# A change to a kernel

A Trainium2 kernel in raw Bass. Each change is traced through the code before it is run; then its result is given, and at the end why.

## The inputs

From the reference program:

~~~python
kernel_name = 'mk_hybrid_d1_jaxref_r8_364c13'
~~~

The reference program's inputs, by name, type and shape:

~~~text
L0_attn_a_x: float32 [4, 512, 512]
L0_attn_a_w1: float32 [512, 512]
L0_attn_a_w2: float32 [512, 512]
L0_attn_a_b2: float32 [512]
L0_attn_a_sparse_mask: float32 [512, 512]
L0_attn_b_Wqkv: float32 [512, 384]
L0_attn_b_bqkv: float32 [384]
L0_attn_b_Wo: float32 [128, 512]
L0_attn_b_bo: float32 [512]
L0_ffn_weight: float32 [512, 512]
L0_ffn_bias: float32 [512]
L0_ffn_centroids: float32 [64, 512]
L0_ffn_assignments: int32 [512]
~~~

## The kernel

This version passes the check below. Parts that the changes do not touch are left out, as marked.

~~~python
from contextlib import ExitStack
import concourse.bass as bass
from concourse import mybir
F32 = mybir.dt.float32
F32R = mybir.dt.float32r
I32 = mybir.dt.int32
ALU = mybir.AluOpType
ACT = mybir.ActivationFunctionType
AX = mybir.AxisListType
P = 128
NB, S, D = 4, 512, 512
TPB = S // P
NT = NB * TPB
KC = D // P
DH = D // 4
NC = 64
EPS = 1e-5
THRESHOLD = 0.01
INV_TEMPERATURE = 10.0
SCALE = float(DH) ** -0.5
T_BANKS = 4
M_BANKS = 4
WARM = 6
FREED_BY_VECTOR = ("attn", "q", "k", "pv", "wo")
def schedule():
    o = []
    dense = []
    def step(*s):
        kind, what, b, t = s
        lag = 6 if dense and dense[0][0] == "dn2" and len(dense) > 2 else 1
        if kind == "M" and len(dense) > lag:
            o.append(("bias_f",) + dense.pop(0))
        while kind in ("blend", "masked") and any(d[1:] == (b, t) for d in dense):
            o.append(("bias_f",) + dense.pop(0))
        o.append(s)
        if kind == "M" and what in ("dn2", "dn4"):
            dense.append(s[1:])
    def transposed(what, b, t):
        step("T", what, b, t)
        step("lo", what, b, t)
    def residual(what, stage, b, t):
        step(what, "", b, t)
        step("stats", stage, b, t)
        if stage == 3 or t == TPB - 1:
            step("rstd", stage, b, t)
    for c in range(KC):
        step("w2", "", 0, c)
        step("w1", "", 0, c)
        step("M", "attn", 0, c)
    for t in range(TPB):
        step("stats", 1, 0, t)
        step("rstd", 1, 0, t)
    step("norm", 1, 0, 0)
    step("norm", 1, 0, 1)
    step("mask_attn", "", 0, 0)
    step("T", "x1", 0, 0)
    step("norm", 1, 0, 2)
    step("mask_attn", "", 0, 1)
# ... lines 59 to 109 left out
    for b in range(1, NB):
        for t in range(TPB):
# ... lines 112 to 121 left out
                    step("stats", 2, b, t - 1)
            step("scaled", "", b, t)
            if b == 1:
                step("stats", 2, 0, t)
            elif t == 0:
                step("M", "cl2", b - 1, 0)
            elif t == 1:
                step("T", "tc2", b - 1, 0)
                step("logit2", "", b - 1, 0)
            elif t == 2:
                step("prob2", "", b - 1, 0)
        if b == 1:
            step("rstd", 2, 0, TPB - 1)
            step("onehot", "", 0, 0)
        if b == NB - 1:
            break
        for t in range(TPB):
            step("M", "dn2", b - 1, t)
            if t < 2:
                step("stats", 1, b + 1, 2 * t)
                step("stats", 1, b + 1, 2 * t + 1)
                if t == 1:
                    step("rstd", 1, b + 1, TPB - 1)
            if b == 1 and t == 0:
                step("M", "cl2", 0, 0)
            if t == 0:
                step("x1", "", b, TPB - 1)
            if b == 1 and t == 1:
                step("T", "tc2", 0, 0)
                step("logit2", "", 0, 0)
            step("T", "x2", b, t)
            step("lo", "x2", b, t)
            step("split_x", "", b + 1, t)
            if b == 1 and t == 2:
                step("prob2", "", 0, 0)
            if t >= 2:
                step("stats", 2, b, 2 * t - 4)
                step("stats", 2, b, 2 * t - 3)
        step("rstd", 2, b, TPB - 1)
    b = NB - 1
    step("T", "x2", b, 0)
    step("T", "x2", b, 1)
    step("x1", "", b, TPB - 1)
    step("lo", "x2", b, 0)
    step("lo", "x2", b, 1)
    step("M", "dn2", b - 1, 0)
    step("T", "x2", b, 2)
    step("T", "x2", b, 3)
    step("lo", "x2", b, 2)
    step("lo", "x2", b, 3)
    step("stats", 2, b, TPB - 1)
    step("rstd", 2, b, TPB - 1)
    last_batch_clusters(step, 2)
    residual("x2", 3, 0, 0)
    residual("x2", 3, 0, 1)
    step("norm", 3, 0, 0)
    residual("x2", 3, 0, 2)
    step("norm", 3, 0, 1)
    step("M", "dn2", b, TPB - 1)
    step("T", "x3", 0, 0)
    residual("x2", 3, 0, 3)
    step("norm", 3, 0, 2)
    step("T", "x3", 0, 1)
    step("lo", "x3", 0, 0)
    step("norm", 3, 0, 3)
    step("lo", "x3", 0, 1)
    step("T", "x3", 0, 2)
    step("rows", "", 0, 0)
    step("early", "q", 0, 0)
    step("early", "k", 0, 0)
    step("T", "x3", 0, 3)
    step("lo", "x3", 0, 2)
    step("early", "v", 0, 0)
    step("lo", "x3", 0, 3)
    blends = [("blend", 4, *divmod(n, TPB)) for n in range(NT - TPB)]
    for b in range(NB):
        step("M", "q", b, 0)
        if b:
            residual("x3", 4, b - 1, TPB - 1)
            transposed("x4", b - 1, 0)
        step("M", "k", b, 0)
        step("lo_q", "", b, 0)
        if b:
            transposed("x4", b - 1, 1)
        step("M", "v", b, 0)
        step("lo_k", "", b, 0)
        if b + 1 < NB:
            for t in range(TPB):
                step("bias_o", "", b, t)
                step("masked", "x2", b + 1, t)
            while b == 0 and dense:
                o.append(("bias_f",) + dense.pop(0))
        else:
            for t in range(TPB):
                step("bias_o", "", b, t)
        if b:
            transposed("x4", b - 1, 2)
            transposed("x4", b - 1, 3)
        for t in range(TPB):
            step("M", "sc", b, t)
            if t == 0:
                step("T", "v", b, 0)
            step("exp", "", b, t)
            if t == 0:
                step("lo", "v", b, 0)
        fill = [("dn4", b - 1, t) for t in range(TPB - 1)] if b else [("dn2", NB - 2, 2), ("dn2", NB - 2, 3)]
        if b == NB - 1:
            fill = fill[:2]
        if b:
            step("M", "cl4", b - 1, 0)
        if b + 1 < NB:
            residual("x2", 3, b + 1, 0)
        if b >= 2:
            for blend in blends[(b - 2) * TPB:(b - 2) * TPB + 2]:
                step(*blend)
        step("T", "p", b, 0)
        if len(fill) > 1:
            step("M", *fill.pop(0))
        step("lo", "p", b, 0)
        if b >= 2:
            for blend in blends[(b - 2) * TPB + 2:(b - 1) * TPB]:
                step(*blend)
        if b and b < NB - 1:
            step("T", "tc4", b - 1, 0)
            step("logit4", "", b - 1, 0)
        if b + 1 < NB:
            residual("x2", 3, b + 1, 1)
        step("T", "p", b, 1)
        if b + 1 < NB:
            step("norm", 3, b + 1, 0)
        if len(fill) > 1:
            step("M", *fill.pop(0))
        step("lo", "p", b, 1)
        step("T", "p", b, 2)
        step("T", "p", b, 3)
        step("lo", "p", b, 2)
        step("lo", "p", b, 3)
        if b + 1 < NB:
            step("norm", 3, b + 1, 1)
            residual("x2", 3, b + 1, 2)
            residual("x2", 3, b + 1, TPB - 1)
        else:
            step("T", "tc4", b - 1, 0)
            step("logit4", "", b - 1, 0)
            step("prob4", "", b - 1, 0)
        step("M" if b < NB - 1 else "early", *fill.pop(0))
        if b + 1 < NB:
            step("T", "x3", b + 1, 0)
            step("norm", 3, b + 1, 2)
            step("lo", "x3", b + 1, 0)
        step("M", "pv", b, 0)
        if b + 1 < NB:
            step("T", "x3", b + 1, 1)
            step("T", "x3", b + 1, 2)
            step("norm", 3, b + 1, TPB - 1)
            if b:
                step("M", "dn4", b - 1, TPB - 1)
        else:
            step("M", "dn4", b - 1, 1)
        step("lo_o", "", b, 0)
        if b + 1 < NB:
            step("lo", "x3", b + 1, 1)
            step("lo", "x3", b + 1, 2)
        if b and b < NB - 1:
            step("T", "x3", b + 1, TPB - 1)
            step("prob4", "", b - 1, 0)
        for t in range(TPB):
            step("M", "wo", b, t)
            if b == 0 and t == 0:
                step("T", "x3", b + 1, TPB - 1)
        if b + 1 < NB:
            step("lo", "x3", b + 1, TPB - 1)
        for t in range(TPB - 1):
            residual("x3", 4, b, t)
    b = NB - 1
    step("M", "dn4", b - 1, 2)
    step("T", "x4", b, 0)
    residual("x3", 4, b, TPB - 1)
    step("T", "x4", b, 1)
    step("lo", "x4", b, 0)
    step("lo", "x4", b, 1)
    step("M", "dn4", b - 1, 3)
    step("T", "x4", b, 2)
    step("T", "x4", b, 3)
    for blend in blends[2 * TPB:2 * TPB + 1]:
        step(*blend)
    step("lo", "x4", b, 2)
    step("lo", "x4", b, 3)
    for blend in blends[2 * TPB + 1:2 * TPB + 3]:
        step(*blend)
    last_batch_clusters(step, 4)
    step("M", "dn4", b, TPB - 1)
    step("blend", 4, b, 0)
    for n in range(NT):
        if n in (NT - 6, NT - 4, NT - 2):
            step("blend", 4, b, (n - NT + 8) // 2)
        step("out", "", *divmod(n, TPB))
    return o
def last_batch_clusters(step, stage):
    b, dense = NB - 1, f"dn{stage}"
    step("early", f"cl{stage}", b, 0)
    step("M", f"cl{stage}", b, 0)
    if stage == 2:
        step("M", dense, b - 1, 1)
    step("T", f"tc{stage}", b, 0)
    step(f"logit{stage}", "", b, 0)
    if stage == 4:
        step("blend", 4, b - 1, TPB - 1)
    else:
        for t in range(TPB):
            step("blend", 2, 0, t)
    step("M", dense, b, 0)
    step("M", dense, b, 1)
    if stage == 2:
        step("M", dense, b, 2)
    step(f"prob{stage}", "", b, 0)
    step(f"best{stage}", "", 0, 0)
    step(f"mask{stage}", "", 0, 0)
    if stage == 4:
        step("M", dense, b, 2)
def program(nc, x_d, xt_d, w1_d, w2t_d, b2_d, sparse_d, wqkv_d, bqkv_d, wo_d, bo_d, ffn_d, fb_d, cen_d,
            assign_d, out_d):
    STEPS = schedule()
    T_AT = {}
    M_AT = {}
    for s in STEPS:
# ... lines 348 to 351 left out
        if s[0] in ("mask2", "mask4"):
            M_AT[s[0], 0, 0] = len(M_AT)
        if s[0] == "M":
            M_AT[s[1:]] = len(M_AT)
    M_JOBS = list(M_AT)
    STAT_AT = {s[1:]: n for n, s in enumerate([s for s in STEPS if s[0] == "stats"])}
    RSTD_AT = {s[1:]: n for n, s in enumerate([s for s in STEPS if s[0] == "rstd"])}
    MASK_AT = {s[1:]: n for n, s in enumerate([s for s in STEPS if s[0] == "masked"])}
    BIAS_F_AT = {s[1:]: n for n, s in enumerate([s for s in STEPS if s[0] == "bias_f"])}
    BLEND_AT = {s[1:]: n for n, s in enumerate([s for s in STEPS if s[0] == "blend"])}
    BIAS_AT = {s[2:]: n for n, s in enumerate([s for s in STEPS if s[0] == "bias_o"])}
    NORM_AT = {s[1:]: n for n, s in enumerate([s for s in STEPS if s[0] == "norm"])}
    HI_JOBS = [j for j in T_AT if j[0] not in ("tc2", "tc4", "colmean", "best2", "best4")]
    HI_AT = {j: n for n, j in enumerate(HI_JOBS)}
    SOFT = [(s[0][-1], s[2]) for s in STEPS if s[0] in ("logit2", "logit4")]
# ... lines 367 to 370 left out
    with ctx:
        def sb(name, shape, dt=F32):
            return ctx.enter_context(nc.sbuf_tensor(name, shape, dt))
        def sem(name):
            return ctx.enter_context(nc.semaphore(name))
        x_tok = sb("x_tok", [P, NT, D])
        y_tok = sb("y_tok", [P, NT, D])
# ... lines 378 to 417 left out
        cl = sb("cl", [P, TPB, NC])
        ce = sb("ce", [P, TPB, NC])
        best = sb("best", [P, TPB, NC])
# ... lines 421 to 426 left out
        rows = sb("rows", [P, D])
# ... lines 428 to 431 left out
        bias_f = sb("bias_f", [P, D])
# ... lines 433 to 439 left out
        mv = sb("mv", [P, 4 * NT, 2])
        rstd = sb("rstd", [P, 4 * NT])
        nbias = sb("nbias", [P, 4 * NT])
# ... lines 443 to 451 left out
        t_bank = [ctx.enter_context(nc.psum_tensor(f"t_bank{i}", [P, 512], F32)) for i in range(T_BANKS)]
        m_bank = [ctx.enter_context(nc.psum_tensor(f"m_bank{i}", [P, 512], F32)) for i in range(M_BANKS)]
# ... lines 454 to 463 left out
        m_done = sem("m_done")
# ... lines 465 to 468 left out
        rstd_done = sem("rstd_done")
# ... lines 470 to 492 left out
        y_masked = sem("y_masked")
# ... lines 494 to 497 left out
        rows_done = sem("rows_done")
        blended = sem("blended")
        queries_done = sem("queries_done")
        best_done = sem("best_done")
        onehot_done = sem("onehot_done")
        chain = sem("chain")
        pchain = sem("pchain")
        stored = sem("stored")
        def m_freed(m):
            if M_JOBS[m][0] == "mask2":
                return rows_done, 1
            if M_JOBS[m][0] == "y1":
                return x1_done, M_JOBS[m][1] * TPB + M_JOBS[m][2] + 1
            dve = M_JOBS[m][0] in FREED_BY_VECTOR
            n = sum((j[0] in FREED_BY_VECTOR) == dve and j[0] not in ("y1", "mask2", "mask4") for j in M_JOBS[:m + 1])
            return (m_dve if dve else m_act), n
        def rstd_ready(engine, stage, b, t):
            engine.wait_ge(rstd_done, RSTD_AT[(stage, b, t) if (stage, b, t) in RSTD_AT else (stage, b, TPB - 1)] + 1)
        def feat(tensor, t):
            return tensor[:, :, t * P:(t + 1) * P]
        def clustered_in(b):
            return (odd_hi, odd_lo) if b == NB - 1 else (even_hi, even_lo)
        def f32(ap):
            return ap.bitcast(F32)
# ... lines 522 to 534 left out
        def bank_view(what, bank):
            if what == "cen":
                return bank[:, 0:KC * NC].rearrange("p (k c) -> p k c", k=KC)
            if what in ("ffn", "v"):
                return bank[:, :]
            return bank[:, :].rearrange("p (k c) -> p k c", k=KC)
        block = ctx.enter_context(nc.Block())
        @block.sync
        def _(sp):
            rows_of = lambda d: d.rearrange("(c p) n -> p c n", p=P)
            def load_x(b):
                sp.dma_start(x_tok[:, b * TPB:(b + 1) * TPB, :], rows_of(x_d[b])).then_inc(ld[f"x{b}"], 16)
            def load_xt(b):
                sp.dma_start(xt_raw[b % 2][:, :, :], rows_of(xt_d[b])).then_inc(ld[f"xt{b}"], 16)
            for c in range(KC):
                rows_c = slice(c * P, (c + 1) * P)
                sp.dma_start(w2_raw[:, c, :], w2t_d[rows_c, :]).then_inc(ld_w2[c], 16)
                sp.dma_start(w1_raw[:, c, :], w1_d[rows_c, :]).then_inc(ld_w1[c], 16)
            for h in range(2):
                sp.dma_start(x_tok[:, 2 * h:2 * h + 2, :], rows_of(x_d[0][2 * h * P:(2 * h + 2) * P, :])).then_inc(ld_x0[h], 16)
            sp.dma_start(sparse, rows_of(sparse_d)).then_inc(ld["sparse"], 16)
            sp.dma_start(b2[:, :], b2_d.rearrange("(a n) -> a n", a=1).broadcast_to([P, D])).then_inc(ld["b2"], 16)
            sp.dma_start(cen_raw, cen_d).then_inc(ld["cen"], 16)
            sp.dma_start(ffn_raw[:, :, :], rows_of(ffn_d)).then_inc(ld["ffn"], 16)
            load_x(1)
            sp.wait_ge(t_done, T_AT["x1", 0, TPB - 1] + 1)
            load_xt(1)
            sp.dma_start(bias_f[:, :], fb_d.rearrange("(a n) -> a n", a=1).broadcast_to([P, D])).then_inc(ld["bias_f"], 16)
            load_x(2)
            sp.dma_start(bqkv[:, :], bqkv_d.rearrange("(j p) -> p j", p=P),
                          allow_slow_non_contiguous=True).then_inc(ld["small"], 16)
            sp.dma_start(assign, assign_d.rearrange("(a n) -> a n", a=1).broadcast_to([P, D])).then_inc(ld["small"], 16)
            sp.wait_ge(t_done, T_AT["ffn", 0, KC - 1] + 1)
            load_xt(2)
            load_x(3)
            sp.wait_ge(attn_split, KC)
            sp.dma_start(wo_raw, wo_d).then_inc(ld["wo"], 16)
            sp.dma_start(wqkv_raw, rows_of(wqkv_d)).then_inc(ld["wqkv"], 16)
            sp.dma_start(bo[:, :], bo_d.rearrange("(a n) -> a n", a=1).broadcast_to([P, D])).then_inc(ld["bias"], 16)
            sp.wait_ge(x_split, TPB)
            load_xt(3)
            outs = [b * TPB + t for kind, _, b, t in STEPS if kind == "out"]
            for at, n in enumerate(outs):
                sp.wait_ge(out_done, at + 1)
                sp.dma_start(out_d[n // TPB, (n % TPB) * P:(n % TPB + 1) * P, :], x_tok[:, n, :]).then_inc(stored, 16)
            sp.wait_ge(stored, 16 * NT)
        @block.gpsimd
        def _(pool):
            pchained = [0]
            def link(ins):
                pchained[0] += 1
                ins.then_inc(pchain, 1)
                pool.wait_ge(pchain, pchained[0])
            pool.memset(ident[:, :], 0.0).then_inc(pchain, 1)
            pchained[0] += 1
            pool.wait_ge(pchain, 1)
            pool.affine_select(out=ident[:, :], in_=ident[:, :], compare_op=ALU.not_equal, fill=1.0,
                               base=0, pattern=[[-1, P]], channel_multiplier=1).then_inc(consts, 1)
            pool.memset(half[:, :], -0.5).then_inc(consts, 1)
            pool.memset(mean_of[:, :], 1.0 / D).then_inc(consts, 1)
            pool.memset(f32(csel[:, :]), 0.0).then_inc(consts, 1)
            pool.memset(best[:, :, :], 0.0).then_inc(consts, 1)
            pool.iota(cluster[:, :], pattern=[[0, 1]], base=0, channel_multiplier=1,
                      allow_small_or_imprecise_dtypes=True).then_inc(consts, 1)
# ... lines 599 to 610 left out
                    pool.tensor_copy(hi, raw).then_inc(late_split, 1)
                else:
                    pool.tensor_tensor(lo, raw, f32(hi), ALU.subtract).then_inc(late_split, 1)
            for kind, what, b, t in STEPS:
                n = b * TPB + t
                if kind == "rstd":
                    single = (what, b, 0) in RSTD_AT
                    i = (what - 1) * NT + (n if single else b * TPB)
                    k = 1 if single else TPB
                    pool.wait_ge(stats_done, STAT_AT[what, b, t] + 1)
                    link(pool.tensor_scalar(ve[:, i:i + k], mv[:, i:i + k, 1], EPS, None, ALU.add))
                    ins = pool.tensor_tensor(rstd[:, i:i + k], ve[:, i:i + k], half[:, 0:k], ALU.pow)
                    if single:
                        link(ins)
                        ins = pool.tensor_scalar(nbias[:, i:i + 1], mv[:, i, 0:1], rstd[:, i:i + 1], -1.0, ALU.mult,
                                                 ALU.mult)
                    ins.then_inc(rstd_done, 1)
                elif kind == "stats":
                    pass
                elif kind == "scaled" and b >= 2:
                    for _ in range(2):
                        if pieces:
                            split_late(*pieces.pop(0))
                elif kind == "split_x":
                    pool.wait_ge(x_hi_done, n - TPB + 1)
# ... lines 636 to 641 left out
                elif kind == "center_f":
                    pool.wait_ge(f_stats, t + 1)
                    pool.tensor_scalar(fmean[:, t:t + 1], fmv[:, t, 0:1], -1.0, None, ALU.mult).then_inc(f_means, 1)
                elif kind == "center_c":
                    pool.wait_ge(f_stats, KC + 1)
                    pool.tensor_scalar(fmean[0:NC, KC:KC + 1], fmv[0:NC, KC, 0:1], -INV_TEMPERATURE, None,
                                       ALU.mult).then_inc(f_means, 1)
                elif kind == "bias_f":
                    if BIAS_F_AT[what, b, t] == 0:
                        pool.wait_ge(ld["bias_f"], 16)
                    pool.wait_ge(*m_freed(M_AT[what, b, t]))
                    pool.tensor_tensor(y_tok[:, n, :], y_tok[:, n, :], bias_f[:, :], ALU.add).then_inc(biased, 1)
                elif kind == "masked" and (what, b, t) in MASK_AT:
                    pool.wait_ge(rows_done, 1)
                    pool.wait_ge(biased, BIAS_F_AT["dn2", b, t] + 1)
                    pool.tensor_tensor(y_tok[:, n, :], y_tok[:, n, :], rows[:, :], ALU.mult).then_inc(y_masked, 1)
                elif kind == "bias_o":
                    pool.wait_ge(norm_done, NORM_AT[3, b, t] + 1)
                    if n == 0:
                        pool.wait_ge(ld["bias"], 16)
                    pool.tensor_tensor(x_tok[:, n, :], x_tok[:, n, :], bo[:, :], ALU.add).then_inc(bo_added, 1)
        @block.scalar
        def _(act):
            for kind, what, b, t in STEPS:
                n = b * TPB + t
                if kind == "w2":
                    act.wait_ge(ld_w2[t], 16)
                    act.activation(w2t_hi[:, t, :], w2_raw[:, t, :], ACT.Copy).then_inc(w2_hi_done, 1)
                elif kind == "w1":
                    act.wait_ge(ld_w1[t], 16)
                    act.activation(w1_hi[:, t, :], w1_raw[:, t, :], ACT.Copy).then_inc(w1_hi_done, 1)
                elif kind == "norm":
                    i = (what - 1) * NT + n
# ... lines 675 to 677 left out
                    elif what == 3 and t == 0:
                        act.wait_ge(x_split, NT - TPB)
                    act.activation(xn_odd[:, t, :], x_tok[:, n, :], ACT.Identity, bias=nbias[:, i:i + 1],
                                   scale=rstd[:, i:i + 1]).then_inc(norm_done, 1)
                elif kind == "T" and (what, b, t) in HI_AT:
                    j = T_AT[what, b, t]
                    act.wait_ge(t_done, j + 1)
                    if what == "x2" and b == NB - 1:
                        act.wait_ge(m_done, M_AT["y1", b, t] + 1)
                    elif what == "x2":
                        act.wait_ge(m_done, (max(M_AT["dn2", b - 1, t], M_AT["cl2", b - 1, 0]) if b
                                             else M_AT["y1", 0, TPB - 1]) + 1)
                    elif what == "x3":
# ... lines 691 to 716 left out
                elif kind == "split_raw":
                    act.wait_ge(*m_freed(M_AT["attn", 0, t]))
                    if t == KC - 1:
                        act.wait_ge(m_done, M_AT["attn", 0, KC - 1] + 1)
                    act.activation(raw_hi[:, t, :], attn_f[:, t, :], ACT.Copy).then_inc(raw_hi_done, 1)
                elif kind == "split_attn":
                    act.wait_ge(attn_centered, t + 1)
                    act.activation(attn_hi[:, t, :], attn_f[:, t, :], ACT.Copy).then_inc(attn_hi_done, 1)
                elif kind == "M" and what not in ("attn", "y1", "wo"):
                    m = M_AT[what, b, t]
                    bank = m_bank[m % M_BANKS]
                    if what != "sc":
                        act.wait_ge(m_done, m + 1)
                    if what in ("dn2", "dn4"):
                        if what == "dn4":
# ... lines 732 to 736 left out
                        elif n == NT - 2:
                            act.wait_ge(x1_done, NT)
                        stage = int(what[-1])
                        i = (stage - 1) * NT + n
                        rstd_ready(act, stage, b, t)
                        act.activation(y_tok[:, n, :], bank[:, :], ACT.Identity,
                                       scale=rstd[:, i:i + 1]).then_inc(m_act, 1)
                    elif what in ("cl2", "cl4"):
                        if what == "cl2" and b:
                            act.wait_ge(t_done, T_AT["tc2", b - 1, 0] + 1)
                        if what == "cl4":
                            act.wait_ge(t_done, (T_AT["tc4", b - 1, 0] if b else T_AT["tc2", NB - 1, 0]) + 1)
                        act.activation(lg[:, :], bank[:, :], ACT.Copy).then_inc(m_act, 1)
                    elif what in ("q", "k"):
                        if b:
                            act.wait_ge(m_done, M_AT["sc", b - 1, TPB - 1] + 1)
                        j = "qk".index(what)
                        if b == 0 and what == "q":
# ... lines 755 to 763 left out
                    elif what == "pv":
                        if b:
                            act.wait_ge(m_done, M_AT["wo", b - 1, TPB - 1] + 1)
                        act.activation(o_hi, bank[:, :], ACT.Copy).then_inc(m_hi, 1)
                elif kind == "exp":
                    m = M_AT["sc", b, t]
# ... lines 770 to 775 left out
                    act.wait_ge(c_shift, SOFT.index((kind[-1], b)) + 1)
                    i = (int(kind[-1]) - 1) * NT + b * TPB
                    for k in range(TPB):
                        ins = act.activation(ce[:, k, :], cl[:, k, :], ACT.Exp, bias=ncmx[:, k:k + 1],
                                             scale=rstd[:, i + k:i + k + 1])
                    ins.then_inc(c_exp, 1)
                elif kind == "rows":
                    m = M_AT["mask2", 0, 0]
                    act.wait_ge(x2_done, TPB)
                    act.activation(rows[:, :], m_bank[m % M_BANKS][:, :], ACT.Copy).then_inc(rows_done, 1)
        @block.vector
        def _(dve):
            chained = [0]
            def link(ins):
                chained[0] += 1
                ins.then_inc(chain, 1)
                dve.wait_ge(chain, chained[0])
            for kind, what, b, t in STEPS:
# ... lines 794 to 803 left out
                elif kind == "stats":
# ... lines 805 to 816 left out
                    link(dve.bn_stats(st[:, at % 2, :], x_tok[:, n, :]))
                    dve.bn_aggr(mv[:, i, :], st[:, at % 2, :]).then_inc(stats_done, 1)
                elif kind == "w1":
                    dve.wait_ge(w1_hi_done, t + 1)
                    dve.tensor_tensor(w1_lo[:, t, :], w1_raw[:, t, :], f32(w1_hi[:, t, :]),
                                      ALU.subtract).then_inc(w1_split, 1)
                elif kind == "mask_attn":
                    m = M_AT["attn", 0, t]
                    if t == 0:
                        dve.wait_ge(ld["sparse"], 16)
                    dve.wait_ge(m_done, m + 1)
                    dve.tensor_tensor(attn_f[:, t, :], m_bank[m % M_BANKS][:, :], sparse[:, t, :],
                                      ALU.mult).then_inc(m_dve, 1)
                elif kind == "split_raw":
                    dve.wait_ge(raw_hi_done, t + 1)
# ... lines 832 to 854 left out
                elif kind == "scaled":
                    dve.wait_ge(m_done, M_AT["y1", b, t] + 1)
                    bank = m_bank[M_AT["y1", b, t] % M_BANKS][:, :]
                    if n == 0:
# ... lines 859 to 861 left out
                    else:
                        rstd_ready(dve, 1, b, t)
                        dve.scalar_tensor_tensor(out=bank, in0=bank, scalar=rstd[:, n:n + 1], in1=b2[:, :],
                                                 op0=ALU.mult, op1=ALU.add).then_inc(biased_1, 1)
                elif kind == "x1":
                    dve.wait_ge(gelu_done, n + 1)
                    dve.tensor_tensor(x_tok[:, n, :], x_tok[:, n, :], m_bank[M_AT["y1", b, t] % M_BANKS][:, :],
                                      ALU.add).then_inc(x1_done, 1)
                elif kind == "blend":
                    dve.wait_ge(biased, BIAS_F_AT["dn%d" % what, b, t] + 1)
                    dve.wait_ge(queries_done, SOFT.index((str(what), b)) + 1)
                    dve.scalar_tensor_tensor(out=y_tok[:, n, :], in0=y_tok[:, n, :],
                                             scalar=qsel[:, what // 2 - 1, n:n + 1], in1=x_tok[:, n, :],
                                             op0=ALU.mult, op1=ALU.add).then_inc(blended, 1)
                elif kind == "out" or kind == "x2" and b == 0:
                    m = M_AT["mask2" if kind == "x2" else "mask4", 0, 0]
                    dve.wait_ge(m_done, m + 1)
                    dve.wait_ge(blended, BLEND_AT[2 if kind == "x2" else 4, b, t] + 1)
                    ins = dve.copy_predicated(x_tok[:, n, :], m_bank[m % M_BANKS][:, :].bitcast(I32), y_tok[:, n, :])
                    ins.then_inc(out_done if kind == "out" else x2_done, 1)
                elif kind == "x2":
                    dve.wait_ge(y_masked, MASK_AT[kind, b, t] + 1)
                    dve.scalar_tensor_tensor(out=x_tok[:, n, :], in0=y_tok[:, n, :], scalar=qsel[:, 0, n:n + 1],
                                             in1=x_tok[:, n, :], op0=ALU.mult, op1=ALU.add).then_inc(x2_done, 1)
                elif kind in ("lo_q", "lo_k"):
                    c = ("lo_q", "lo_k").index(kind)
# ... lines 888 to 892 left out
                elif kind == "lo_o":
# ... lines 894 to 896 left out
                    dve.wait_ge(m_hi, 3 * b + 3)
                    dve.tensor_tensor(o_lo, m_bank[m % M_BANKS][:, :], f32(o_hi), ALU.subtract).then_inc(m_dve, 1)
                elif kind == "exp":
                    m = M_AT["sc", b, t]
                    dve.wait_ge(m_done, m + 1)
                    link(dve.tensor_reduce(out=mx[:, n:n + 1], in_=m_bank[m % M_BANKS][:, :], op=ALU.max, axis=AX.X))
                    dve.tensor_scalar(nmx[:, n:n + 1], mx[:, n:n + 1], -SCALE, None, ALU.mult).then_inc(max_done, 1)
                elif kind == "x3":
                    m = M_AT["wo", b, t]
                    dve.wait_ge(m_done, m + 1)
                    dve.wait_ge(bo_added, BIAS_AT[b, t] + 1)
                    dve.scalar_tensor_tensor(out=x_tok[:, n, :], in0=m_bank[m % M_BANKS][:, :],
                                             scalar=rden[:, n:n + 1], in1=x_tok[:, n, :],
                                             op0=ALU.mult, op1=ALU.add).then_inc(m_dve, 1)
                elif kind in ("logit2", "logit4"):
                    tc = T_AT["tc" + kind[-1], b, 0]
# ... lines 913 to 915 left out
                    if at:
                        dve.wait_ge(c_exp, at)
                    dve.tensor_reduce(out=cl[:, :, :], in_=bank, op=ALU.add, axis=AX.X).then_inc(t_free, 1)
                    dve.wait_ge(t_free, tc + 1)
                    link(dve.tensor_reduce(out=cmx[:, :], in_=cl[:, :, :], op=ALU.max, axis=AX.X))
                    i = (int(kind[-1]) - 1) * NT + b * TPB
                    rstd_ready(dve, int(kind[-1]), b, TPB - 1)
                    dve.scalar_tensor_tensor(out=ncmx[:, :], in0=cmx[:, :], scalar=-1.0, in1=rstd[:, i:i + TPB],
                                             op0=ALU.mult, op1=ALU.mult).then_inc(c_shift, 1)
                elif kind in ("prob2", "prob4"):
                    at = SOFT.index((kind[-1], b))
# ... lines 927 to 953 left out
            def products(bank, pairs, first=True, last=True):
                count = 3 * len(pairs)
                n = 0
                for (a_hi, a_lo), (w_hi, w_lo) in pairs:
                    for a, w in ((a_hi, w_hi), (a_lo, w_hi), (a_hi, w_lo)):
                        ins = pe.matmul(bank, a, w, start=(first and n == 0), stop=(last and n == count - 1))
                        n += 1
                return ins
            def t_free_for(j):
                if j >= T_BANKS:
                    pe.wait_ge(t_free, j - T_BANKS + 1)
                return t_bank[j % T_BANKS]
            def m_free_for(m):
                if m >= M_BANKS:
                    pe.wait_ge(*m_freed(m - M_BANKS))
                return m_bank[m % M_BANKS][:, :]
            def split_ready(what, b, t):
                pe.wait_ge(t_free, T_AT[what, b, t] + 1)
            def columns_of(kind, what, b):
                if kind == "early":
                    return slice(0, S // 2)
                return slice(S // 2 if ("early", what, b, 0) in STEPS else 0, S)
            def chunks_of(kind, what, b, t):
                if kind == "early":
                    return range(KC // 2)
                return range(KC // 2 if ("early", what, b, t) in STEPS else 0, KC)
# ... lines 980 to 1091 left out
                            split_ready("x3", b, tiles - 1)
# ... lines 1093 to 1121 left out
_INS = ["L0_attn_a_x", "L0_attn_a_xt", "L0_attn_a_w1", "L0_attn_a_w2", "L0_attn_a_b2", "L0_attn_a_sparse_mask", "L0_attn_b_Wqkv",
        "L0_attn_b_bqkv", "L0_attn_b_Wo", "L0_attn_b_bo", "L0_ffn_weight", "L0_ffn_bias", "L0_ffn_centroids",
        "L0_ffn_assignments"]
def kernel(**inputs):
# ... lines 1126 to 1131 left out
    for name in _INS:
        a = np.ascontiguousarray(layouts[name] if name in layouts else inputs[name])
        arrays[f"in_{name}"] = a
        args.append(nc.dram_tensor(f"in_{name}", a.shape, mybir.dt.from_np(a.dtype), kind="ExternalInput").ap())
    out = nc.dram_tensor("out", (NB, S, D), F32, kind="ExternalOutput").ap()
# ... lines 1137 to 1140 left out
~~~

## The check

Each version is built for the chip and then run in the instruction-level simulator with its race detector on. The run must end, and the outputs must be finite and agree with the reference within bounds. A version can fail by a data race, a semaphore race, a deadlock, NaN or inf, wrong values, a read of memory that it has not written, or a refusal by the build. The simulator fills memory that was never written with NaN and refuses most reads of bytes that still belong to an earlier tile.

## Change 1, to the kernel above

~~~diff
--- before.py
+++ after.py
@@ -41,15 +41,15 @@
     def residual(what, stage, b, t):
         step(what, "", b, t)
         step("stats", stage, b, t)
-        if stage == 3 or t == TPB - 1:
-            step("rstd", stage, b, t)
+        step("rstd", stage, b, t)
     for c in range(KC):
         step("w2", "", 0, c)
         step("w1", "", 0, c)
         step("M", "attn", 0, c)
     for t in range(TPB):
         step("stats", 1, 0, t)
-        step("rstd", 1, 0, t)
+        if t % 2:
+            step("rstd", 1, 0, t)
     step("norm", 1, 0, 0)
     step("norm", 1, 0, 1)
     step("mask_attn", "", 0, 0)
@@ -125,16 +125,22 @@
                 step("stats", 2, 0, t)
             elif t == 0:
                 step("M", "cl2", b - 1, 0)
+                step("stats", 2, b - 1, 0)
+                step("stats", 2, b - 1, 1)
             elif t == 1:
+                step("stats", 2, b - 1, 2)
+                step("stats", 2, b - 1, 3)
+                step("rstd", 2, b - 1, TPB - 1)
+            elif t == 2:
                 step("T", "tc2", b - 1, 0)
                 step("logit2", "", b - 1, 0)
-            elif t == 2:
-                step("prob2", "", b - 1, 0)
         if b == 1:
             step("rstd", 2, 0, TPB - 1)
             step("onehot", "", 0, 0)
         if b == NB - 1:
             break
+        if b > 1:
+            step("prob2", "", b - 1, 0)
         for t in range(TPB):
             step("M", "dn2", b - 1, t)
             if t < 2:
@@ -142,22 +148,23 @@
                 step("stats", 1, b + 1, 2 * t + 1)
                 if t == 1:
                     step("rstd", 1, b + 1, TPB - 1)
-            if b == 1 and t == 0:
-                step("M", "cl2", 0, 0)
             if t == 0:
                 step("x1", "", b, TPB - 1)
+            if b == 1 and t == 0:
+                continue
             if b == 1 and t == 1:
+                step("M", "cl2", 0, 0)
+                step("T", "x2", b, 0)
+                step("lo", "x2", b, 0)
+                step("split_x", "", b + 1, 0)
+            if b == 1 and t == 2:
                 step("T", "tc2", 0, 0)
                 step("logit2", "", 0, 0)
             step("T", "x2", b, t)
             step("lo", "x2", b, t)
             step("split_x", "", b + 1, t)
-            if b == 1 and t == 2:
-                step("prob2", "", 0, 0)
-            if t >= 2:
-                step("stats", 2, b, 2 * t - 4)
-                step("stats", 2, b, 2 * t - 3)
-        step("rstd", 2, b, TPB - 1)
+        if b == 1:
+            step("prob2", "", 0, 0)
     b = NB - 1
     step("T", "x2", b, 0)
     step("T", "x2", b, 1)
@@ -171,52 +178,73 @@
     step("lo", "x2", b, 3)
     step("stats", 2, b, TPB - 1)
     step("rstd", 2, b, TPB - 1)
-    last_batch_clusters(step, 2)
+    step("prob2", "", b - 1, 0)
+    step("early", "cl2", b, 0)
+    step("M", "cl2", b, 0)
+    step("M", "dn2", b - 1, 1)
+    step("T", "tc2", b, 0)
+    step("logit2", "", b, 0)
+    for t in range(TPB):
+        step("blend", 2, 0, t)
+    step("M", "dn2", b, 0)
+    step("M", "dn2", b, 1)
+    step("prob2", "", b, 0)
+    step("early", "dn2", b, 2)
+    step("best2", "", 0, 0)
+    step("M", "dn2", b, 2)
+    step("mask2", "", 0, 0)
     residual("x2", 3, 0, 0)
     residual("x2", 3, 0, 1)
     step("norm", 3, 0, 0)
-    residual("x2", 3, 0, 2)
-    step("norm", 3, 0, 1)
     step("M", "dn2", b, TPB - 1)
     step("T", "x3", 0, 0)
-    residual("x2", 3, 0, 3)
+    step("norm", 3, 0, 1)
+    step("x2", "", 0, 2)
+    step("lo", "x3", 0, 0)
+    step("stats", 3, 0, 2)
+    step("rstd", 3, 0, 2)
+    step("M", "dn2", b - 1, 2)
+    step("T", "x3", 0, 1)
     step("norm", 3, 0, 2)
-    step("T", "x3", 0, 1)
-    step("lo", "x3", 0, 0)
+    step("x2", "", 0, 3)
+    step("lo", "x3", 0, 1)
+    step("stats", 3, 0, 3)
+    step("rstd", 3, 0, 3)
+    step("T", "x3", 0, 2)
     step("norm", 3, 0, 3)
-    step("lo", "x3", 0, 1)
-    step("T", "x3", 0, 2)
-    step("rows", "", 0, 0)
+    step("lo", "x3", 0, 2)
     step("early", "q", 0, 0)
     step("early", "k", 0, 0)
     step("T", "x3", 0, 3)
-    step("lo", "x3", 0, 2)
+    step("rows", "", 0, 0)
     step("early", "v", 0, 0)
     step("lo", "x3", 0, 3)
-    blends = [("blend", 4, *divmod(n, TPB)) for n in range(NT - TPB)]
+    blends = [("blend", 4, *divmod(n, TPB)) for n in range(NT - 2 * TPB)]
     for b in range(NB):
+        last = b == NB - 1
         step("M", "q", b, 0)
         if b:
-            residual("x3", 4, b - 1, TPB - 1)
+            step("x3", "", b - 1, TPB - 1)
             transposed("x4", b - 1, 0)
         step("M", "k", b, 0)
         step("lo_q", "", b, 0)
         if b:
             transposed("x4", b - 1, 1)
+            step("stats", 4, b - 1, 0)
+            step("stats", 4, b - 1, 1)
         step("M", "v", b, 0)
         step("lo_k", "", b, 0)
-        if b + 1 < NB:
-            for t in range(TPB):
-                step("bias_o", "", b, t)
+        for t in range(TPB):
+            step("bias_o", "", b, t)
+            if not last:
                 step("masked", "x2", b + 1, t)
-            while b == 0 and dense:
-                o.append(("bias_f",) + dense.pop(0))
-        else:
-            for t in range(TPB):
-                step("bias_o", "", b, t)
         if b:
-            transposed("x4", b - 1, 2)
-            transposed("x4", b - 1, 3)
+            step("stats", 4, b - 1, 2)
+            step("stats", 4, b - 1, 3)
+            step("rstd", 4, b - 1, TPB - 1)
+        if b == 1:
+            transposed("x4", 0, 2)
+            transposed("x4", 0, 3)
         for t in range(TPB):
             step("M", "sc", b, t)
             if t == 0:
@@ -224,121 +252,114 @@
             step("exp", "", b, t)
             if t == 0:
                 step("lo", "v", b, 0)
-        fill = [("dn4", b - 1, t) for t in range(TPB - 1)] if b else [("dn2", NB - 2, 2), ("dn2", NB - 2, 3)]
-        if b == NB - 1:
-            fill = fill[:2]
-        if b:
-            step("M", "cl4", b - 1, 0)
-        if b + 1 < NB:
+        if b == 1:
+            step("M", "cl4", 0, 0)
+        if not last:
             residual("x2", 3, b + 1, 0)
-        if b >= 2:
-            for blend in blends[(b - 2) * TPB:(b - 2) * TPB + 2]:
-                step(*blend)
         step("T", "p", b, 0)
-        if len(fill) > 1:
-            step("M", *fill.pop(0))
+        step("M", *(("dn2", NB - 2, 3) if b == 0 else ("dn4", 0, 0) if b == 1 else ("dn4", b - 2, 2)))
         step("lo", "p", b, 0)
-        if b >= 2:
-            for blend in blends[(b - 2) * TPB + 2:(b - 1) * TPB]:
-                step(*blend)
-        if b and b < NB - 1:
-            step("T", "tc4", b - 1, 0)
-            step("logit4", "", b - 1, 0)
-        if b + 1 < NB:
+        if not last:
             residual("x2", 3, b + 1, 1)
         step("T", "p", b, 1)
-        if b + 1 < NB:
+        if not last:
             step("norm", 3, b + 1, 0)
-        if len(fill) > 1:
-            step("M", *fill.pop(0))
+        if b >= 2:
+            step("T", "x4", b - 1, 2)
         step("lo", "p", b, 1)
+        if b >= 2:
+            step("lo", "x4", b - 1, 2)
         step("T", "p", b, 2)
         step("T", "p", b, 3)
         step("lo", "p", b, 2)
         step("lo", "p", b, 3)
-        if b + 1 < NB:
+        if not last:
             step("norm", 3, b + 1, 1)
             residual("x2", 3, b + 1, 2)
-            residual("x2", 3, b + 1, TPB - 1)
-        else:
-            step("T", "tc4", b - 1, 0)
-            step("logit4", "", b - 1, 0)
-            step("prob4", "", b - 1, 0)
-        step("M" if b < NB - 1 else "early", *fill.pop(0))
-        if b + 1 < NB:
+            residual("x2", 3, b + 1, 3)
+        if b == 1:
+            step("M", "dn4", 0, 1)
+        if b >= 2:
+            step("M", "dn4", b - 2, 3)
+        if not last:
             step("T", "x3", b + 1, 0)
             step("norm", 3, b + 1, 2)
             step("lo", "x3", b + 1, 0)
         step("M", "pv", b, 0)
-        if b + 1 < NB:
+        if b == 1:
+            step("T", "tc4", 0, 0)
+            step("logit4", "", 0, 0)
+        if b >= 2:
+            step("T", "x4", b - 1, 3)
+        if not last:
             step("T", "x3", b + 1, 1)
             step("T", "x3", b + 1, 2)
             step("norm", 3, b + 1, TPB - 1)
-            if b:
-                step("M", "dn4", b - 1, TPB - 1)
-        else:
-            step("M", "dn4", b - 1, 1)
         step("lo_o", "", b, 0)
-        if b + 1 < NB:
+        if b >= 2:
+            step("lo", "x4", b - 1, 3)
+            step("M", "cl4", b - 1, 0)
+        if not last:
             step("lo", "x3", b + 1, 1)
             step("lo", "x3", b + 1, 2)
-        if b and b < NB - 1:
             step("T", "x3", b + 1, TPB - 1)
-            step("prob4", "", b - 1, 0)
+            step("lo", "x3", b + 1, TPB - 1)
         for t in range(TPB):
             step("M", "wo", b, t)
-            if b == 0 and t == 0:
-                step("T", "x3", b + 1, TPB - 1)
-        if b + 1 < NB:
-            step("lo", "x3", b + 1, TPB - 1)
+        if b == 1:
+            step("prob4", "", 0, 0)
         for t in range(TPB - 1):
-            residual("x3", 4, b, t)
+            step("x3", "", b, t)
+        if b == 2:
+            step("M", "dn4", 1, 0)
+            step("T", "tc4", 1, 0)
+            step("M", "dn4", 1, 1)
+            step("logit4", "", 1, 0)
+            step("prob4", "", 1, 0)
+        for blend in blends[:4]:
+            if b >= 2:
+                step(*blends.pop(0))
     b = NB - 1
-    step("M", "dn4", b - 1, 2)
+    step("M", "dn4", b - 1, 0)
+    step("x3", "", b, TPB - 1)
     step("T", "x4", b, 0)
-    residual("x3", 4, b, TPB - 1)
     step("T", "x4", b, 1)
     step("lo", "x4", b, 0)
     step("lo", "x4", b, 1)
-    step("M", "dn4", b - 1, 3)
     step("T", "x4", b, 2)
     step("T", "x4", b, 3)
-    for blend in blends[2 * TPB:2 * TPB + 1]:
-        step(*blend)
     step("lo", "x4", b, 2)
     step("lo", "x4", b, 3)
-    for blend in blends[2 * TPB + 1:2 * TPB + 3]:
-        step(*blend)
-    last_batch_clusters(step, 4)
-    step("M", "dn4", b, TPB - 1)
-    step("blend", 4, b, 0)
+    for t in range(TPB):
+        step("stats", 4, b, t)
+    step("rstd", 4, b, TPB - 1)
+    step("early", "cl4", b, 0)
+    step("M", "cl4", b, 0)
+    step("T", "tc4", b - 1, 0)
+    step("logit4", "", b - 1, 0)
+    step("M", "dn4", b - 1, 1)
+    step("T", "tc4", b, 0)
+    step("prob4", "", b - 1, 0)
+    step("logit4", "", b, 0)
+    step("M", "dn4", b - 1, 2)
+    step("M", "dn4", b - 1, 3)
+    for t in range(2):
+        step("blend", 4, b - 1, t)
+    step("prob4", "", b, 0)
+    step("early", "dn4", b, 0)
+    step("best4", "", 0, 0)
+    step("M", "dn4", b, 0)
+    step("mask4", "", 0, 0)
+    step("rows", "", 1, 0)
+    for t in range(1, TPB):
+        step("M", "dn4", b, t)
     for n in range(NT):
-        if n in (NT - 6, NT - 4, NT - 2):
-            step("blend", 4, b, (n - NT + 8) // 2)
+        if n in (2, 3):
+            step("blend", 4, b - 1, n)
+        if n >= NT - TPB:
+            step("blend", 4, b, n % TPB)
         step("out", "", *divmod(n, TPB))
     return o
-def last_batch_clusters(step, stage):
-    b, dense = NB - 1, f"dn{stage}"
-    step("early", f"cl{stage}", b, 0)
-    step("M", f"cl{stage}", b, 0)
-    if stage == 2:
-        step("M", dense, b - 1, 1)
-    step("T", f"tc{stage}", b, 0)
-    step(f"logit{stage}", "", b, 0)
-    if stage == 4:
-        step("blend", 4, b - 1, TPB - 1)
-    else:
-        for t in range(TPB):
-            step("blend", 2, 0, t)
-    step("M", dense, b, 0)
-    step("M", dense, b, 1)
-    if stage == 2:
-        step("M", dense, b, 2)
-    step(f"prob{stage}", "", b, 0)
-    step(f"best{stage}", "", 0, 0)
-    step(f"mask{stage}", "", 0, 0)
-    if stage == 4:
-        step("M", dense, b, 2)
 def program(nc, x_d, xt_d, w1_d, w2t_d, b2_d, sparse_d, wqkv_d, bqkv_d, wo_d, bo_d, ffn_d, fb_d, cen_d,
             assign_d, out_d):
     STEPS = schedule()
@@ -355,7 +376,12 @@
             M_AT[s[1:]] = len(M_AT)
     M_JOBS = list(M_AT)
     STAT_AT = {s[1:]: n for n, s in enumerate([s for s in STEPS if s[0] == "stats"])}
-    RSTD_AT = {s[1:]: n for n, s in enumerate([s for s in STEPS if s[0] == "rstd"])}
+    RSTD_AT, RSTD_FROM = {}, {}
+    for n, (_, stage, b, t) in enumerate([s for s in STEPS if s[0] == "rstd"]):
+        first = max([i + 1 for i in range(t) if (stage, b, i) in RSTD_AT], default=0)
+        RSTD_FROM[stage, b, t] = first
+        for i in range(first, t + 1):
+            RSTD_AT[stage, b, i] = n
     MASK_AT = {s[1:]: n for n, s in enumerate([s for s in STEPS if s[0] == "masked"])}
     BIAS_F_AT = {s[1:]: n for n, s in enumerate([s for s in STEPS if s[0] == "bias_f"])}
     BLEND_AT = {s[1:]: n for n, s in enumerate([s for s in STEPS if s[0] == "blend"])}
@@ -504,15 +530,15 @@
         pchain = sem("pchain")
         stored = sem("stored")
         def m_freed(m):
-            if M_JOBS[m][0] == "mask2":
-                return rows_done, 1
+            if M_JOBS[m][0] in ("mask2", "mask4"):
+                return rows_done, 1 + (M_JOBS[m][0] == "mask4")
             if M_JOBS[m][0] == "y1":
                 return x1_done, M_JOBS[m][1] * TPB + M_JOBS[m][2] + 1
             dve = M_JOBS[m][0] in FREED_BY_VECTOR
             n = sum((j[0] in FREED_BY_VECTOR) == dve and j[0] not in ("y1", "mask2", "mask4") for j in M_JOBS[:m + 1])
             return (m_dve if dve else m_act), n
         def rstd_ready(engine, stage, b, t):
-            engine.wait_ge(rstd_done, RSTD_AT[(stage, b, t) if (stage, b, t) in RSTD_AT else (stage, b, TPB - 1)] + 1)
+            engine.wait_ge(rstd_done, RSTD_AT[stage, b, t] + 1)
         def feat(tensor, t):
             return tensor[:, :, t * P:(t + 1) * P]
         def clustered_in(b):
@@ -614,19 +640,19 @@
             for kind, what, b, t in STEPS:
                 n = b * TPB + t
                 if kind == "rstd":
-                    single = (what, b, 0) in RSTD_AT
-                    i = (what - 1) * NT + (n if single else b * TPB)
-                    k = 1 if single else TPB
+                    first = RSTD_FROM[what, b, t]
+                    i, k = (what - 1) * NT + b * TPB + first, t - first + 1
                     pool.wait_ge(stats_done, STAT_AT[what, b, t] + 1)
+                    normed = (what, b, t) in NORM_AT
+                    if normed:
+                        pool.tensor_scalar(nbias[:, i:i + k], mv[:, i:i + k, 0], -1.0, None, ALU.mult).then_inc(pchain, 1)
+                        pchained[0] += 1
                     link(pool.tensor_scalar(ve[:, i:i + k], mv[:, i:i + k, 1], EPS, None, ALU.add))
                     ins = pool.tensor_tensor(rstd[:, i:i + k], ve[:, i:i + k], half[:, 0:k], ALU.pow)
-                    if single:
+                    if normed:
                         link(ins)
-                        ins = pool.tensor_scalar(nbias[:, i:i + 1], mv[:, i, 0:1], rstd[:, i:i + 1], -1.0, ALU.mult,
-                                                 ALU.mult)
+                        ins = pool.tensor_tensor(nbias[:, i:i + k], nbias[:, i:i + k], rstd[:, i:i + k], ALU.mult)
                     ins.then_inc(rstd_done, 1)
-                elif kind == "stats":
-                    pass
                 elif kind == "scaled" and b >= 2:
                     for _ in range(2):
                         if pieces:
@@ -779,9 +805,14 @@
                         ins = act.activation(ce[:, k, :], cl[:, k, :], ACT.Exp, bias=ncmx[:, k:k + 1],
                                              scale=rstd[:, i + k:i + k + 1])
                     ins.then_inc(c_exp, 1)
-                elif kind == "rows":
+                elif kind == "rows" and b == 0:
                     m = M_AT["mask2", 0, 0]
                     act.wait_ge(x2_done, TPB)
+                    act.activation(rows[:, :], m_bank[m % M_BANKS][:, :], ACT.Copy).then_inc(rows_done, 1)
+                elif kind == "rows":
+                    m = M_AT["mask4", 0, 0]
+                    act.wait_ge(m_done, m + 1)
+                    act.wait_ge(y_masked, len(MASK_AT))
                     act.activation(rows[:, :], m_bank[m % M_BANKS][:, :], ACT.Copy).then_inc(rows_done, 1)
         @block.vector
         def _(dve):
@@ -874,10 +905,15 @@
                                              scalar=qsel[:, what // 2 - 1, n:n + 1], in1=x_tok[:, n, :],
                                              op0=ALU.mult, op1=ALU.add).then_inc(blended, 1)
                 elif kind == "out" or kind == "x2" and b == 0:
-                    m = M_AT["mask2" if kind == "x2" else "mask4", 0, 0]
-                    dve.wait_ge(m_done, m + 1)
+                    if kind == "x2":
+                        m = M_AT["mask2", 0, 0]
+                        dve.wait_ge(m_done, m + 1)
+                        mask = m_bank[m % M_BANKS]
+                    else:
+                        dve.wait_ge(rows_done, 2)
+                        mask = rows
                     dve.wait_ge(blended, BLEND_AT[2 if kind == "x2" else 4, b, t] + 1)
-                    ins = dve.copy_predicated(x_tok[:, n, :], m_bank[m % M_BANKS][:, :].bitcast(I32), y_tok[:, n, :])
+                    ins = dve.copy_predicated(x_tok[:, n, :], mask[:, :].bitcast(I32), y_tok[:, n, :])
                     ins.then_inc(out_done if kind == "out" else x2_done, 1)
                 elif kind == "x2":
                     dve.wait_ge(y_masked, MASK_AT[kind, b, t] + 1)
~~~

### Trace

1. The hunks in order.
   - `residual` always emits `rstd`. Stage 1 of batch 0 gets `rstd` only at t = 1 and 3.
   - Stage-2 stats for batch b-1 move into the `scaled` loop, and `prob2` moves later (`mv`, `rstd`, `c_shift`, `c_exp`).
   - The b == 1 `dn2` loop is rearranged (t banks, `lg`).
   - The tail of stage 2 is written out. It has `early dn2`, `best2`, `M dn2 (3,2)`, then `mask2`, and `M dn2 (2,2)` moves ahead of the q/k/v jobs. `rows` moves behind `T x3 (0,3)` (m banks, `rows_done`, `t_done`).
   - The per-batch loop moves `x4`, `cl4`, `dn4`, `tc4`, the blends and the stats.
   - The final tail adds `rows` (1,0) and `early dn4`.
   - `RSTD_FROM` and `RSTD_AT` become ranges. `m_freed` covers mask4 with `rows_done` 2.
   - The pool `rstd` is rewritten with `nbias` over k columns (`pchain`).
   - Scalar gets a second `rows` write, and Vector's `out` reads `rows`.

2. `rstd` ranges. For stage 1, batch 0, the step at t=1 finds no earlier key, so first=0 and k=2. At t=3 the keys 0 and 1 exist, so first=2 and k=2. For stage 3 each t gives k=1. For stage 2, batch 1, only t=3 exists, giving first=0 and k=4. `rstd_ready` looks up (1,0,0) as index 0, and every t has a key. The wait on `STAT_AT[what,b,t]+1` covers the lower tiles, since their stats come earlier on Vector. This closes.

3. Pool chain. `nbias` = -mean increments `pchain` with no wait, and `ve` increments through `link`, which waits for the sum of both. With start value c the wait is c+2, which needs both increments, so neither can stand in for the other. Then `pow` is linked before `nbias * rstd` reads `rstd` and `nbias`. Only SBUF operands are used, so the GpSimd ban on PSUM does not matter. `pow` into `rstd` has no later same-step reader without a wait. This closes.

4. Stage-2 stats. In the b=2 `scaled` loop, stats (2,1,0) and (2,1,1) come at t=0, (2,1,2), (2,1,3) and rstd (2,1,3) at t=1, and `logit2` (1) at t=2. `dn2 (1,t)` scales after that. For b=3 the same happens for batch 2, with `prob2` (2) after the loop and before `logit2` (3). SOFT order stays 0,1,2,3 and each prob precedes the next logit. For b=1, `tc2`/`logit2` (0) are at t=2 of the `dn2` loop, after `cl2` at t=1. This closes as far as the lines are printed; the exp waits are partly left out.

5. The stage-2 tail, m banks. `M_AT` numbers each "M" step and each mask step in schedule order. Let c be the number of `M cl2 (3)`. The steps then give:
   - cl2(3) = c
   - dn2(2,1) = c+1
   - dn2(3,0) = c+2
   - dn2(3,1) = c+3
   - dn2(3,2) = c+4
   - mask2 = c+5
   - dn2(3,3) = c+6
   - dn2(2,2) = c+7
   - q(0) = c+8
   - k(0) = c+9
   - v(0) = c+10

   "early" steps get no number. With `M_BANKS = 4`, k(0) shares its bank with mask2, because c+9-4 = c+5. Before the change dn2(2,2) was not there. Then q was c+7, k c+8 and v c+9, so v held the mask's bank.

6. When is mask2's bank released? `m_freed(c+5)` returns `rows_done, 1`. That increment comes only from Scalar's `rows` step at b=0. The new order is `early q`, `early k`, `T x3 (0,3)`, `rows`, `early v`. Does `early k` need the bank? It writes the first half of the columns into k's bank (`columns_of("early", ...)` is `slice(0, S // 2)`). The bank rule is `pe.wait_ge(*m_freed(m - M_BANKS))`, here `rows_done >= 1`. The PE loop body that handles "early" is left out. It must take the bank before writing, or else it overwrites mask2 before Scalar's `rows` reads it.

7. Can Scalar reach `rows` while PE waits at `early k`? Scalar walks STEPS in order. Before `rows` it meets `T x3 (0,3)`, a HI job (the excluded names do not include x3), and executes `act.wait_ge(t_done, j + 1)` with j = `T_AT["x3",0,3]`. That count is raised by PE's `T x3 (0,3)`, which comes after `early k` in STEPS. So PE waits for `rows_done` from Scalar, and Scalar waits for `t_done` from PE. Neither engine's stream passes a wait whose semaphore is short. Could an earlier increment meet either one? `rows_done` starts at 0 and its other increment is the mask4 one, at the end. `t_done` for j+1 counts T jobs in order and needs that very T. The cycle holds on every schedule.

8. Is the old order free of it? There `rows` preceded `early q`, and its wait `x2_done >= TPB` is met by x2(0,3), which depends on nothing from q or k. So the old order closed, and the moved `rows` combined with the extra job dn2(2,2) is what closes the loop.

9. Remaining places. In the final tail `M cl4 (3)` precedes `T tc4 (2)`. Scalar's copy into `lg` waits for `T_AT["tc4",2,0]+1`, while the printed PE rule makes that transpose depend on a T bank and on cl4(2)'s copy, both earlier. No cycle is visible. mask4 is followed only by dn4(3,1), (3,2) and (3,3), so its bank is not reused.

10. The second `rows` write waits for `y_masked >= len(MASK_AT)`, so all Pool readers are finished. `out` waits for `rows_done >= 2`, and `rows` in SBUF, bitcast to I32, is a legal mask shape of [P, 512]. The blends list has 8 entries, with 4 popped at b=2 and 4 at b=3; (2,t) and (3,t) come in the tail. This closes.

11. Weighing. The bank cycle of steps 5 to 7 is certain if "early" waits through the bank rule, and it comes before any output. If the hidden lines omitted that wait, the same spot would give wrong values instead, with `early k` overwriting mask2 before `rows` reads it. The printed helper and the earlier placement of `rows` point to the wait. The forecast is a hang at `early k` of batch 0, with Scalar held at `T x3 (0,3)`.

Verdict before the run: it deadlocks (chance of passing: 5 in 100).

### Result

The version deadlocked.

~~~text
DeadlockException: Deadlock detected!
simulate(): machine quiescent with 41 timeline(s) still parked — deadlock:
  core 0 I-1628: parked on SemWait { wait: SyncWait { sync_type: semaphore, id: 127, ant_name: Some("t_hi"), wait_mode: sem_ge_imm, wait_value: Some(29), wait_reg: None }, receive_overhead_ns: 7 }
  core 0 I-286: parked on SemWait { wait: SyncWait { sync_type: semaphore, id: 163, ant_name: Some("rows_done"), wait_mode: sem_ge_imm, wait_value: Some(1), wait_reg: None }, receive_overhead_ns: 8 }
  core 0 I-2973: parked on SemWait { wait: SyncWait { sync_type: semaphore, id: 163, ant_name: Some("rows_done"), wait_mode: sem_ge_imm, wait_value: Some(1), wait_reg: None }, receive_overhead_ns: 29 }
[cut]
~~~

## Trying a fix

Steps 5 to 7 found this fault. The `rows_done` waits for 1 at I-286 and I-2973 are likely Pool's `masked` and PE's bank wait; `t_hi` 29 is likely Vector's `lo` of x3 (0,3). `rows` must precede `early k`. The message is cut.

~~~diff
--- before.py
+++ after.py
@@ -214,8 +214,8 @@
     step("norm", 3, 0, 3)
     step("lo", "x3", 0, 2)
+    step("rows", "", 0, 0)
     step("early", "q", 0, 0)
     step("early", "k", 0, 0)
     step("T", "x3", 0, 3)
-    step("rows", "", 0, 0)
     step("early", "v", 0, 0)
     step("lo", "x3", 0, 3)
~~~

Scalar now reaches `rows` after `T x3 (0,2)`. Its wait `x2_done >= TPB` needs only the four x2 steps of batch 0, all earlier and independent of q and k. PE can then take the mask's bank for `early k` and go on to `T x3 (0,3)`. No job number changes. The remaining risk is a fault hidden behind the hang, in the rearranged dn4 and cl4 steps or the second `rows`, whose waits are partly left out. Chance of passing: 81 in 100.

The patched version passed the check.

The run confirms that the cycle is gone and that no second fault stood behind it; the patched version was not run on a chip. The patch cures the fault and keeps the added job. It gives up only the later place of `rows`. "`rows` must precede `early k`" is too strong: `T x3 (0,3)` ahead of `early k` would break the cycle too. The message names no engine, so the engines given for the parked waits are inferred: Pool's wait in `masked` is printed, but the body for "early" and the lines that use `t_hi` are left out.

## Why change 1 failed

The deciding rule is from the code: `m_free_for` makes a job wait for the release of the job four numbers earlier, and each engine takes its waits in order. Before the change v, not k, held mask2's bank, and `rows` stood ahead of `T x3 (0,3)` in Scalar's stream. On a chip. The same hang would be expected (not run), since the Trainium skill's hang page lists unsatisfiable semaphore waits as a cause.

The trace in hindsight. The forecast was right. Steps 5 to 7 decided it, and they hold on a recount. Step 9 overstates what is printed: `t_free_for` shows the T bank, while no printed PE line shows that `T tc4 (2)` waits for cl4(2)'s copy. Step 6 rested on a left-out line, that the "early" body takes its bank through `m_free_for`; the deadlock and the pass of the patched version support this. Step 8 is right that both the moved `rows` and the extra job were needed. Steps 4 and 9 touch left-out exp and PE lines; the patched version passes with those places unchanged, which in the simulator supports steps 2 to 4, 9 and 10.

To carry over. When a change to a schedule adds, removes or moves a job in a rotating set of PSUM banks, or moves the step that frees one, renumber the jobs and check that the freeing engine reaches its release without waiting for work that the engine of the bank's next user issues only after that user.
